# Start-up rescheduling: first pair's h split shared between Pool and Vector, last two start q tiles moved behind the first scores, filler matmuls on the tensor engine

A Trainium2 kernel in raw Bass, reviewed for correctness before it was run.

## The reference

~~~python
import numpy as np
import jax
import jax.numpy as jnp
def _softmax(x, axis=-1):
    return jax.nn.softmax(x, axis=axis)
def _gelu(x):
    return jax.nn.gelu(x, approximate=True)
def _silu(x):
    return jax.nn.silu(x)
def _sigmoid(x):
    return jax.nn.sigmoid(x)
def _layernorm(x, axis=-1, eps=1e-5):
    m = jnp.mean(x, axis=axis, keepdims=True)
    v = jnp.var(x, axis=axis, keepdims=True)
    return (x - m) / jnp.sqrt(v + eps)
def _scatter_add(tgt, idx, src, axis=0):
    return tgt.at[idx].add(src)
def _segment_sum(src, seg, n):
    return jax.ops.segment_sum(src, seg, n)
kernel_name = 'mk_conv_seq_d1_conv_nhwc512_d904c1'
def setup_inputs(seed: int = 0):
    np.random.seed(seed)
    _w = jnp.asarray
    def _rec_inputs():
        import jax
        import jax.numpy as jnp
        _gk = jax.random.key(seed)
        x = 7.22e-05 + 1 * jax.random.normal(jax.random.fold_in(_gk, 1), (16, 32, 32, 512), jnp.float32)
        return x
    x = _rec_inputs()
    def _L0_conv_setup():
        import jax, jax.numpy as jnp
        import numpy as np
        N_HEADS = 8
        GROUPS = 32
        EPS = 1e-06
        def _group_norm(x, scale, bias):
            B, T, C = x.shape
            xg = x.reshape(B, T, GROUPS, C // GROUPS)
            mean = xg.mean(axis=(1, 3), keepdims=True)
            var = xg.var(axis=(1, 3), keepdims=True)
            xg = (xg - mean) * jax.lax.rsqrt(var + EPS)
            return xg.reshape(B, T, C) * scale + bias
        def _qkv_attention(qkv):
            bs, length, width = qkv.shape
            ch = width // (3 * N_HEADS)
            q, k, v = jnp.split(qkv, 3, axis=-1)
            scale = 1.0 / np.sqrt(np.sqrt(ch))
            q = (q * scale).reshape(bs * N_HEADS, length, ch)
            k = (k * scale).reshape(bs * N_HEADS, length, ch)
            v = v.reshape(bs * N_HEADS, length, ch)
            weight = jnp.einsum('btc,bsc->bts', q, k)
            weight = jax.nn.softmax(weight.astype(jnp.float32), axis=-1).astype(qkv.dtype)
            a = jnp.einsum('bts,bsc->btc', weight, v)
            return a.reshape(bs, length, -1)
        key = jax.random.key(seed)
        ks = jax.random.split(key, 4)
        B, H, W, C = (16, 32, 32, 512)
        x = jax.random.normal(ks[0], (B, H, W, C), dtype=jnp.float32)
        norm_scale = jnp.ones((C,), dtype=jnp.float32)
        norm_bias = jnp.zeros((C,), dtype=jnp.float32)
        qkv_w = jax.random.normal(ks[1], (C, 3 * C), dtype=jnp.float32) / np.sqrt(C)
        qkv_b = jax.random.normal(ks[2], (3 * C,), dtype=jnp.float32) * 0.02
        proj_w = jax.random.normal(ks[3], (C, C), dtype=jnp.float32) / np.sqrt(C)
        proj_b = jnp.zeros((C,), dtype=jnp.float32)
        return {'x': x, 'norm_scale': norm_scale, 'norm_bias': norm_bias, 'qkv_w': qkv_w, 'qkv_b': qkv_b, 'proj_w': proj_w, 'proj_b': proj_b}
    _L0_conv_all = _L0_conv_setup()
    _L0_conv_in = {k: v for k, v in _L0_conv_all.items() if k in ('norm_scale', 'norm_bias', 'qkv_w', 'qkv_b', 'proj_w', 'proj_b', )}
    del _L0_conv_all
    return {
        "x": x,
        "L0_conv_norm_scale": _L0_conv_in["norm_scale"],
        "L0_conv_norm_bias": _L0_conv_in["norm_bias"],
        "L0_conv_qkv_w": _L0_conv_in["qkv_w"],
        "L0_conv_qkv_b": _L0_conv_in["qkv_b"],
        "L0_conv_proj_w": _L0_conv_in["proj_w"],
        "L0_conv_proj_b": _L0_conv_in["proj_b"],
    }
def reference(x, L0_conv_norm_scale, L0_conv_norm_bias, L0_conv_qkv_w, L0_conv_qkv_b, L0_conv_proj_w, L0_conv_proj_b):
    import jax
    import jax.numpy as jnp
    def _L0_conv_ref(x, norm_scale, norm_bias, qkv_w, qkv_b, proj_w, proj_b):
        import jax, jax.numpy as jnp
        import numpy as np
        N_HEADS = 8
        GROUPS = 32
        EPS = 1e-06
        def _group_norm(x, scale, bias):
            B, T, C = x.shape
            xg = x.reshape(B, T, GROUPS, C // GROUPS)
            mean = xg.mean(axis=(1, 3), keepdims=True)
            var = xg.var(axis=(1, 3), keepdims=True)
            xg = (xg - mean) * jax.lax.rsqrt(var + EPS)
            return xg.reshape(B, T, C) * scale + bias
        def _qkv_attention(qkv):
            bs, length, width = qkv.shape
            ch = width // (3 * N_HEADS)
            q, k, v = jnp.split(qkv, 3, axis=-1)
            scale = 1.0 / np.sqrt(np.sqrt(ch))
            q = (q * scale).reshape(bs * N_HEADS, length, ch)
            k = (k * scale).reshape(bs * N_HEADS, length, ch)
            v = v.reshape(bs * N_HEADS, length, ch)
            weight = jnp.einsum('btc,bsc->bts', q, k)
            weight = jax.nn.softmax(weight.astype(jnp.float32), axis=-1).astype(qkv.dtype)
            a = jnp.einsum('bts,bsc->btc', weight, v)
            return a.reshape(bs, length, -1)
        b = x.shape[0]
        spatial = x.shape[1:-1]
        c = x.shape[-1]
        xf = x.reshape(b, -1, c)
        h = _group_norm(xf, norm_scale, norm_bias)
        qkv = h @ qkv_w + qkv_b
        h = _qkv_attention(qkv)
        h = h @ proj_w + proj_b
        return (xf + h).reshape(b, *spatial, c)
    def _gn(v, G=32, eps=1e-5):
        B_, H_, W_, C_ = v.shape
        g = v.reshape(B_, H_, W_, G, C_ // G)
        m = jnp.mean(g, axis=(1, 2, 4), keepdims=True)
        s = jnp.var(g, axis=(1, 2, 4), keepdims=True)
        return ((g - m) / jnp.sqrt(s + eps)).reshape(v.shape)
    def _ln_c(v, eps=1e-6):
        m = jnp.mean(v, axis=-1, keepdims=True)
        s = jnp.var(v, axis=-1, keepdims=True)
        return (v - m) / jnp.sqrt(s + eps)
    def _ln_t(v, eps=1e-5):
        m = jnp.mean(v, axis=-1, keepdims=True)
        s = jnp.var(v, axis=-1, keepdims=True)
        return (v - m) / jnp.sqrt(s + eps)
    def _to_tokens(v):
        B_, H_, W_, C_ = v.shape
        return v.reshape(B_, H_ * W_, C_)
    def _from_tokens(t, like):
        return t.reshape(like.shape)
    x = _L0_conv_ref(x, L0_conv_norm_scale, L0_conv_norm_bias, L0_conv_qkv_w, L0_conv_qkv_b, L0_conv_proj_w, L0_conv_proj_b)
    return x
_drawn_inputs = setup_inputs
def setup_inputs(seed=0):
    import zlib
    import numpy as np
    out = dict(_drawn_inputs(seed))
    spreads = {'L0_conv_norm_scale': (1.0, 0.6),
     'L0_conv_norm_bias': (0.0, 0.1),
     'L0_conv_proj_b': (0.0, 0.1)}
    factors = {'L0_conv_qkv_b': 8.0}
    for name, (base, spread) in spreads.items():
        noise = np.random.default_rng([zlib.crc32(name.encode()), seed]).standard_normal(out[name].shape)
        drawn = base * np.exp(spread * noise) if base else spread * noise
        out[name] = jnp.asarray(drawn.astype(out[name].dtype))
    for name, factor in factors.items():
        out[name] = (out[name] * factor).astype(out[name].dtype)
    return out
~~~

## The kernel before

This version passed the check below.

~~~python
from contextlib import ExitStack
import concourse.bass as bass
from concourse import mybir
F32 = mybir.dt.float32
F32R = mybir.dt.float32r
ALU = mybir.AluOpType
ACT = mybir.ActivationFunctionType
AX = mybir.AxisListType
P = 128
BATCHES, TOKENS, C = 16, 1024, 512
BLOCKS = TOKENS // P
CH = 64
CHUNKS = C // CH
NPOS = P * CHUNKS
KT = C // P
GROUP = C // 32
EPS = 1e-6
SPB = BLOCKS * CHUNKS
N_SLOTS = BATCHES * SPB
N_BLOCKS = BATCHES * BLOCKS
N_HALVES = 2 * N_BLOCKS
N_PAIRS = N_BLOCKS // 2
PPB = BLOCKS // 2
Q = 32
QUADS = P // Q
HALF = 4
LOAD_AT = {42: (0, 2), 54: (1, 2), 58: (2, 2), 6: (3, 1), 10: (4, 1), 22: (5, 1), 26: (6, 1), 38: (7, 1)}
TURN_AT = {52: (0, 2), 56: (1, 2), 4: (2, 1), 8: (3, 1), 20: (4, 1), 24: (5, 1), 36: (6, 1), 40: (7, 1)}
STAT_AT = {56: (0, 2), 60: (1, 2), 8: (2, 1), 12: (3, 1), 24: (4, 1), 28: (5, 1), 36: (6, 1), 40: (7, 1)}
AGGREGATE_SLOT = 40
GROUP_MEAN_SLOT = 44
GROUP_VAR_SLOT = 46
LARGE = {0: [("v", 0), ("v", 1)], 4: [("proj", 0), ("qk", 0), ("qk", 1)],
         8: [("qk", 2), ("qk", 3), ("qk", 4), ("qk", 5)], 12: [("qk", 6), ("proj", 1), ("qk", 7)]}
QK_TILES = [0, 1, 4, 5, 2, 3, 6, 7]
START_TILES = [4, 5, 6, 7, 0, 1, 2, 3]
SMALL_BEFORE = 2
MOVE_LAG = 4
SPREAD_LAG = 8
ATTEND_LAG = 10
EVAC_LAG = 12
def within(n, count):
    return 0 <= n < count
def before_start(b):
    return b == -1
def at_least(engine, sem, count):
    if count > 0:
        engine.wait_ge(sem, count)
def group_product(k):
    return {GROUP_MEAN_SLOT: 0, GROUP_VAR_SLOT: 1}.get(k)
def ring_of(i, parity):
    return 1 + parity if i else 0
def both_of(parity):
    return slice(0, 2) if parity == 0 else slice(0, 3, 2)
def attention_block(nc, x, norm_scale, norm_bias, qkv_w, qkv_b, proj_w, proj_b, out):
    x_t = x.rearrange("b h w c -> b (h w) c").rearrange("b (n t) c -> b n t c", t=P)
    out_t = out.rearrange("b h w c -> b (h w) c").rearrange("b (n t) c -> b n t c", t=P)
    with ExitStack() as ctx:
        def sb(name, shape, dt=F32):
            return ctx.enter_context(nc.sbuf_tensor(name, shape, dt))
        def ps(name, shape):
            return ctx.enter_context(nc.psum_tensor(name, shape, F32))
        def sem(name):
            return ctx.enter_context(nc.semaphore(name))
        w_hi = sb("w_hi", [P, KT, 3 * C], F32R)
        w_lo = sb("w_lo", [P, KT, 3 * C], F32R)
        pw_hi = sb("pw_hi", [P, KT, C], F32R)
        pw_lo = sb("pw_lo", [P, KT, C], F32R)
        xt_sb = sb("xt_sb", [P, PPB, KT, 2 * P])
        h_hi = sb("h_hi", [P, KT, 2 * P], F32R)
        h_lo = sb("h_lo", [P, KT, 2 * P], F32R)
        x_res = sb("x_res", [P, C])
        x_next = sb("x_next", [P, C])
        q_hi = [sb(f"qh_{n}", [P, 3, CHUNKS // 2, P], F32R) for n in "eo"]
        q_lo = [sb(f"ql_{n}", [P, 3, CHUNKS // 2, P], F32R) for n in "eo"]
        k_hi = sb("kh", [P, 3, CHUNKS // 2, P], F32R)
        k_lo = sb("kl", [P, 3, CHUNKS // 2, P], F32R)
        v_sb = sb("v", [P, 3, C])
        staged = [sb(f"staged{i}", [P, 2, 2 * P]) for i in range(2)]
        probs = [sb(f"probs{i}", [P, NPOS]) for i in range(2)]
        turned = [sb(f"turned{i}", [P, QUADS, HALF * CHUNKS * Q]) for i in range(2)]
        probs_t = [sb(f"probs_t{i}", [P, QUADS, HALF * CHUNKS * Q]) for i in range(2)]
        attn_hi = sb("attn_hi", [P, 2, 2 * P], F32R)
        attn_lo = sb("attn_lo", [P, 2, 2 * P], F32R)
        attn = sb("attn", [P, 2 * P])
        v_bias = sb("v_bias", [P, C])
        p_bias = sb("p_bias", [P, C])
        ident = sb("ident", [P, P])
        group_avg = sb("group_avg", [P, P])
        qk_bias = sb("qk_bias", [P, 2 * KT])
        n_scale = sb("n_scale", [P, KT])
        n_bias = sb("n_bias", [P, KT])
        bn = sb("bn", [P, KT, BLOCKS, 6])
        mv = sb("mv", [P, KT, 2])
        gmv = sb("gmv", [P, KT, 2])
        dmean = sb("dmean", [P, KT])
        dsq = sb("dsq", [P, KT])
        gvar = sb("gvar", [P, KT])
        rstd = sb("rstd", [P, KT])
        mean_a = sb("mean_a", [P, KT])
        half_neg = sb("half_neg", [P, KT])
        x_mul = sb("x_mul", [P, KT])
        x_add = sb("x_add", [P, KT])
        neg_max = sb("neg_max", [P, 4])
        row_sum = sb("row_sum", [P, 2, HALF])
        inv_sum = sb("inv_sum", [P, 2, HALF])
        inv_wide = sb("inv_wide", [P, HALF * CH])
        w_stage = [probs_t[t // 2][:, :, :].rearrange("p a f -> p (a f)")[:, (t % 2) * 3 * C:(t % 2 + 1) * 3 * C]
                   for t in range(KT)]
        pw_stage = [probs_t[t // 2][:, :, :].rearrange("p a f -> p (a f)")[:, 6 * C + (t % 2) * C:6 * C + (t % 2 + 1) * C]
                    for t in range(KT)]
        x_start = [turned[0][:, n, :] for n in range(PPB)]
        s_ps = [ps(f"s_ps{i}", [P, NPOS]) for i in range(2)]
        c_ps = [ps(f"c_ps{i}", [P, C]) for i in range(2)]
        pv_ps = [ps(f"pv_ps{i}", [P, 2, 2 * P]) for i in range(2)]
        w_loaded = [sem(f"w_loaded{i}") for i in range(3)]
        pw_loaded = sem("pw_loaded")
        const_loaded = sem("const_loaded")
        wide_loaded = sem("wide_loaded")
        const_made = sem("const_made")
        w_rounded = sem("w_rounded")
        w_ready = sem("w_ready")
        bias_scaled = sem("bias_scaled")
        pool_chain = sem("pool_chain")
        x_loaded = sem("x_loaded")
        stored = sem("stored")
        x_start_loaded = [sem(f"x_start_loaded{i}") for i in range(PPB)]
        xs_loaded = sem("xs_loaded")
        xt_turned = sem("xt_turned")
        bn_done = sem("bn_done")
        aggregated = sem("aggregated")
        mean_off = sem("mean_off")
        group_full = sem("group_full")
        group_taken = sem("group_taken")
        affine_ready = sem("affine_ready")
        xt_normed = sem("xt_normed")
        h_rounded = sem("h_rounded")
        h_split = sem("h_split")
        affine_step = sem("affine_step")
        residual_ready = sem("residual_ready")
        qk_full = sem("qk_full")
        qk_staged = sem("qk_staged")
        qk_rounded = sem("qk_rounded")
        qk_ready = sem("qk_ready")
        v_full = sem("v_full")
        v_ready = sem("v_ready")
        scores_full = sem("scores_full")
        max_ready = sem("max_ready")
        probs_ready = sem("probs_ready")
        probs_turned = sem("probs_turned")
        moved = [[sem(f"moved{i}{n}") for n in range(QUADS)] for i in range(2)]
        inv_ready = sem("inv_ready")
        inv_widened = sem("inv_widened")
        inv_full = sem("inv_full")
        inv_taken = sem("inv_taken")
        pv_done = sem("pv_done")
        attn_scaled = sem("attn_scaled")
        attn_rounded = sem("attn_rounded")
        attn_ready = sem("attn_ready")
        proj_full = sem("proj_full")
        out_ready = sem("out_ready")
        def attended_pair(b, k):
            return PPB * b + k // 16
        def made_pair(b, k):
            return PPB * b + k // 16 + 1
        def qk_tile(b, n):
            return START_TILES[n] if before_start(b) else QK_TILES[n]
        def proj_block(b, k, n):
            return BLOCKS * b + 2 * (k // 16) - 2 + n
        def xt_pair(b, k):
            return PPB * b + k // 16 + 2
        def half_at(b, k, lag):
            return 2 * BLOCKS * b + (k - lag) // HALF
        def moved_count(half):
            return 64 * (half // 2 + 1)
        units = [(k, i) for k in range(0, SPB, HALF) for i in range(len(LARGE[k % 16]))]
        small_ps = s_ps[0][:, 0:C]
        def bank(k, i):
            return c_ps[units.index((k, i)) % 2]
        def emptied(b, k, i):
            kind, n = LARGE[k % 16][i]
            if kind == "proj":
                h = proj_block(b, k, n)
                return within(h, N_BLOCKS), out_ready, h + 1
            if kind == "qk":
                g = made_pair(b, k)
                return within(g, N_PAIRS), qk_staged, 2 * KT * g + n + 1
            g = attended_pair(b, k)
            return within(g, N_PAIRS), v_ready, 2 * g + n + 1
        def await_bank(pe, b, k, i):
            at = units.index((k, i))
            for back in range(2, 2 * len(units) + 1, 2):
                bb = b + (at - back) // len(units)
                if bb < -1:
                    return
                exists, taken, count = emptied(bb, *units[(at - back) % len(units)])
                if exists:
                    pe.wait_ge(taken, count)
                    return
        def group_product_taken(b, k):
            return group_taken, 2 * (b + 1) + group_product(k) + 1
        def batches(slot):
            for b in range(-1, BATCHES):
                for k in range(SPB):
                    slot(b, k)
            for k in range(16):
                slot(BATCHES, k)
        def in_steps(step):
            return lambda b, k: step(b, k) if k % 2 == 0 else None
        def load_x_start(queue, n):
            for z in range(QUADS):
                tiles = x_t[0, 2 * n:2 * n + 2, :, P * z:P * (z + 1)].rearrange("n (a i) c -> i (n a) c", i=Q)
                queue.dma_start(x_start[n][Q * z:Q * (z + 1), :].rearrange("p (m c) -> p m c", c=P), tiles
                                ).then_inc(x_start_loaded[n], 16)
        block = ctx.enter_context(nc.Block())
        @block.sync
        def _(sp):
            def load_weight_rows(sp, part, t):
                cols = slice(part * C, (part + 1) * C)
                for z in range(QUADS):
                    rows = qkv_w[P * z + Q * t:P * z + Q * (t + 1), cols]
                    sp.dma_start(w_stage[t][Q * z:Q * (z + 1), cols], rows).then_inc(w_loaded[part], 16)
            for n in range(2):
                load_x_start(sp, n)
            for part in (1, 0, 2):
                for t in range(KT):
                    load_weight_rows(sp, part, t)
            for t in range(KT):
                sp.dma_start(pw_stage[t], proj_w[t * P:(t + 1) * P, :]).then_inc(pw_loaded, 16)
            def load_x_tile(nb, u):
                if 0 < nb < BATCHES:
                    at_least(sp, xt_turned, BLOCKS * nb + u)
                    for z in range(QUADS):
                        part = x_t[nb, u, :, P * z:P * (z + 1)].rearrange("(a i) c -> i a c", i=Q)
                        sp.dma_start(x_next[Q * z:Q * (z + 1), :].rearrange("p (a c) -> p a c", a=QUADS), part
                                     ).then_inc(xs_loaded, 16)
            def move_half(b, k):
                n = (k - MOVE_LAG) // HALF
                half = 2 * BLOCKS * b + n
                if not within(half, N_HALVES):
                    return
                at_least(sp, probs_turned, HALF * half + HALF)
                at_least(sp, pv_done, half - 1)
                for step in range(QUADS):
                    for a in range(QUADS):
                        to = (a + step) % QUADS
                        sp.dma_start(probs_t[n % 2][Q * to:Q * (to + 1), a, :],
                                     turned[n % 2][Q * a:Q * (a + 1), to, :]).then_inc(moved[n % 2][to], 16)
            def slot(b, k):
                if k % HALF == MOVE_LAG % HALF:
                    move_half(b, k)
                if k in LOAD_AT:
                    load_x_tile(b + LOAD_AT[k][1], LOAD_AT[k][0])
            batches(slot)
            sp.wait_ge(stored, 16 * N_BLOCKS)
        @block.tensor
        def _(pe):
            def scores(b, k):
                s = SPB * b + k
                g, i, c, parity = PPB * b + k // 16, (k // 8) % 2, k % 8, (k // 16) % 2
                at = ring_of(i, parity)
                if g == 0 and i == 0:
                    pe.wait_ge(qk_ready, START_TILES.index(c // 2) + 1)
                elif k % 16 == 0:
                    pe.wait_ge(qk_ready, 2 * KT * (g + 1))
                if within(s - 2, N_SLOTS):
                    pe.wait_ge(probs_ready, s - 1)
                if group_product(k - 2) is not None and within(b + 1, BATCHES):
                    pe.wait_ge(*group_product_taken(b, k - 2))
                for n, (q, keys) in enumerate(((q_hi, k_hi), (q_hi, k_lo), (q_lo, k_hi))):
                    for par, rows in enumerate((slice(0, CH), slice(CH, P))):
                        last = nc.tensor.matmul(s_ps[k % 2][:, par * C:(par + 1) * C], q[c % 2][rows, at, c // 2, :],
                                                keys[rows, at, :, :].rearrange("p j t -> p (j t)"),
                                                start=(n == 0), stop=(n == 2))
                last.then_inc(scores_full, 1)
            def spread_inverse(b, k):
                n = (k - SPREAD_LAG) // HALF
                half, side = 2 * BLOCKS * b + n, n % 2
                pe.wait_ge(inv_widened, half + 1)
                at_least(pe, attn_scaled, half - 1)
                for u in range(2):
                    last = nc.tensor.transpose(pv_ps[side][:, 1, u * P:(u + 1) * P], inv_wide[:, u * P:(u + 1) * P],
                                               ident[:, :])
                last.then_inc(inv_full, 1)
            def attend(b, k):
                n = (k - ATTEND_LAG) // HALF
                half, side = 2 * BLOCKS * b + n, n % 2
                i, parity = (n // 2) % 2, (n // 4) % 2
                for quad in range(QUADS):
                    pe.wait_ge(moved[n % 2][quad], 64 * (BLOCKS * b + n // 2 + 1))
                if n % 4 == 0:
                    pe.wait_ge(v_ready, 2 * (PPB * b + n // 4) + 1)
                if n % 4 == 2:
                    pe.wait_ge(v_ready, 2 * (PPB * b + n // 4) + 2)
                for kt in range(8):
                    chunk = 2 * (kt % 4) + kt // 4
                    for par in range(2):
                        p_t = probs_t[n % 2][:, :, :].rearrange("p a (u r k i) -> p r k u a i", u=2, r=2, k=CHUNKS)
                        last = nc.tensor.matmul(
                            pv_ps[side][CH * par:CH * (par + 1), 0, :],
                            v_sb[:, ring_of(i, parity), CH * chunk:CH * (chunk + 1)],
                            p_t[:, par, kt, :, :, :],
                            start=(kt == 0), stop=(kt == 7))
                last.then_inc(pv_done, 1)
            def project(b, k, i, n):
                h, c = proj_block(b, k, n), bank(k, i)
                if not within(h, N_BLOCKS):
                    return
                if h == 0:
                    pe.wait_ge(w_ready, 3 + KT)
                pe.wait_ge(attn_ready, 2 * h + 2)
                await_bank(pe, b, k, i)
                for j in range(KT):
                    a_hi = attn_hi[:, j // 2, (j % 2) * P:(j % 2 + 1) * P]
                    a_lo = attn_lo[:, j // 2, (j % 2) * P:(j % 2 + 1) * P]
                    nc.tensor.matmul(c[:, :], a_hi, pw_hi[:, j, :], start=(j == 0), stop=False)
                    nc.tensor.matmul(c[:, :], a_hi, pw_lo[:, j, :], start=False, stop=False)
                    last = nc.tensor.matmul(c[:, :], a_lo, pw_hi[:, j, :], start=False, stop=(j == KT - 1))
                last.then_inc(proj_full, 1)
            def make_qk(b, k, i, n):
                g, c, tile = made_pair(b, k), bank(k, i), qk_tile(b, n)
                if not within(g, N_PAIRS):
                    return
                if before_start(b) and n == 0:
                    pe.wait_ge(w_ready, 1)
                if before_start(b) and n == KT:
                    pe.wait_ge(w_ready, 2)
                await_bank(pe, b, k, i)
                for t in range(KT):
                    if n == 0 and t % 2 == 0:
                        pe.wait_ge(h_split, 2 * g + t // 2 + 1)
                    wh, wl = (w[:, t, tile * P:(tile + 1) * P] for w in (w_hi, w_lo))
                    nc.tensor.matmul(c[:, 0:2 * P], wh, h_hi[:, t, :], start=(t == 0), stop=False)
                    nc.tensor.matmul(c[:, 0:2 * P], wh, h_lo[:, t, :], start=False, stop=False)
                    last = nc.tensor.matmul(c[:, 0:2 * P], wl, h_hi[:, t, :], start=False, stop=(t == KT - 1))
                last.then_inc(qk_full, 1)
            def make_v(b, k, i, n):
                if not within(attended_pair(b, k), N_PAIRS):
                    return
                c = bank(k, i)
                if attended_pair(b, k) == 0 and n == 0:
                    pe.wait_ge(w_ready, 3)
                await_bank(pe, b, k, i)
                for t in range(KT):
                    hh, hl = (h[:, t, n * P:(n + 1) * P] for h in (h_hi, h_lo))
                    nc.tensor.matmul(c[:, :], hh, w_hi[:, t, 2 * C:3 * C], start=(t == 0), stop=False)
                    nc.tensor.matmul(c[:, :], hh, w_lo[:, t, 2 * C:3 * C], start=False, stop=False)
                    last = nc.tensor.matmul(c[:, :], hl, w_hi[:, t, 2 * C:3 * C], start=False, stop=(t == KT - 1))
                last.then_inc(v_full, 1)
            def average_groups(b, k):
                n = group_product(k)
                if n is None or not within(b + 1, BATCHES):
                    return
                if not before_start(b):
                    pe.wait_ge(probs_ready, SPB * b + k + 1)
                pe.wait_ge(aggregated, 2 * (b + 1) + n + 1)
                src = mv[:, :, :].rearrange("p t s -> p (t s)") if n == 0 else dsq[:, :]
                nc.tensor.matmul(small_ps[:, 0:(2 - n) * KT], group_avg[:, :], src,
                                 start=True, stop=True).then_inc(group_full, 1)
            make = {"v": make_v, "qk": make_qk, "proj": project}
            def step(b, k):
                s = SPB * b + k
                if within(s, N_SLOTS):
                    scores(b, k)
                    scores(b, k + 1)
                if k % HALF == 0:
                    if within(s - SPREAD_LAG, N_SLOTS):
                        spread_inverse(b, k)
                    for i, (kind, n) in enumerate(LARGE[k % 16]):
                        if i == SMALL_BEFORE:
                            average_groups(b, k)
                        make[kind](b, k, i, n)
                else:
                    if within(s - ATTEND_LAG, N_SLOTS):
                        attend(b, k)
                    average_groups(b, k)
            pe.wait_ge(const_made, 2)
            batches(in_steps(step))
        @block.scalar
        def _(act):
            def softmax_exp(b, k):
                s = SPB * b + k
                act.wait_ge(max_ready, s + 1)
                nc.scalar.activation(probs[k % 2][:, :], s_ps[k % 2][:, :], ACT.Exp,
                                     bias=neg_max[:, k % 4:k % 4 + 1],
                                     accum_out=row_sum[:, (k // HALF) % 2, k % HALF:k % HALF + 1]
                                     ).then_inc(probs_ready, 1)
            def stage_qk(b, k, i):
                n = LARGE[k % 16][i][1]
                g, c, tile = made_pair(b, k), bank(k, i), qk_tile(b, n)
                if not within(g, N_PAIRS):
                    return
                act.wait_ge(qk_full, 2 * KT * g + n + 1)
                if before_start(b) and n == 0:
                    act.wait_ge(bias_scaled, 1)
                at_least(act, qk_ready, 2 * KT * g + n - 1)
                if tile >= KT:
                    nc.scalar.activation(staged[n % 2][:, 0, :], c[:, 0:2 * P], ACT.Identity,
                                         bias=qk_bias[:, tile:tile + 1]).then_inc(qk_staged, 1)
                    return
                for par, of in enumerate((slice(0, CH), slice(CH, P))):
                    for to in (slice(0, CH), slice(CH, P)):
                        last = nc.scalar.activation(staged[n % 2][to, par, :], c[of, 0:2 * P], ACT.Identity,
                                                    bias=qk_bias[of, tile:tile + 1])
                last.then_inc(qk_staged, 1)
            def store(b, n):
                h = BLOCKS * b + n
                if within(h, N_BLOCKS):
                    act.wait_ge(out_ready, h + 1)
                    act.dma_start(out_t[h // BLOCKS, h % BLOCKS], x_res[:, :]).then_inc(stored, 16)
            def load_residual(b, n):
                h = BLOCKS * b + n
                if within(h, N_BLOCKS):
                    at_least(act, stored, 16 * h)
                    act.dma_start(x_res[:, :], x_t[b + n // BLOCKS, n % BLOCKS]).then_inc(x_loaded, 16)
            def norm_x(b, k, n):
                if k == 3 * 16:
                    act.wait_ge(affine_ready, b + 2)
                for ct in (2 * n, 2 * n + 1):
                    x_ct = xt_sb[:, (k // 16 + 1) % PPB, ct, :]
                    last = nc.scalar.activation(x_ct, x_ct, ACT.Identity,
                                                bias=x_add[:, ct:ct + 1], scale=x_mul[:, ct:ct + 1])
                last.then_inc(xt_normed, 1)
            def take_inverse(b, k):
                n = (k - EVAC_LAG) // HALF
                half, side = 2 * BLOCKS * b + n, n % 2
                act.wait_ge(pv_done, half + 1)
                at_least(act, attn_ready, half)
                nc.scalar.copy(attn[:, :], pv_ps[side][:, 1, :]).then_inc(inv_taken, 1)
            def round_qkv_weights(part):
                act.wait_ge(w_loaded[part], 16 * KT * QUADS)
                cols = slice(part * C, (part + 1) * C)
                for t in range(KT):
                    nc.scalar.activation(w_hi[:, t, cols], w_stage[t][:, cols], ACT.Identity,
                                         scale=CH ** -0.5 if part == 1 else 1.0).then_inc(w_rounded, 1)
            def round_proj_weights():
                act.wait_ge(pw_loaded, 16 * KT)
                for t in range(KT):
                    nc.scalar.copy(pw_hi[:, t, :], pw_stage[t]).then_inc(w_rounded, 1)
            def step(b, k):
                s = SPB * b + k
                if k % HALF == EVAC_LAG % HALF and within(s - EVAC_LAG, N_SLOTS):
                    take_inverse(b, k)
                if within(s, N_SLOTS):
                    softmax_exp(b, k)
                if k % 16 == 8:
                    stage_qk(b, k, 0)
                if within(s, N_SLOTS):
                    softmax_exp(b, k + 1)
                if k % 16 == 0:
                    load_residual(b, 2 * (k // 16) - 2)
                if k % 16 == 8:
                    load_residual(b, 2 * (k // 16) - 1)
                if k % 16 == 12:
                    stage_qk(b, k, 0)
                if k % 16 == 4:
                    stage_qk(b, k, 1)
                if k % 16 == 4 or k % 16 == 12:
                    stage_qk(b, k, 2)
                if k % 16 == 8:
                    stage_qk(b, k, 1)
                    stage_qk(b, k, 2)
                    stage_qk(b, k, 3)
                if k % 16 == 6:
                    store(b, 2 * (k // 16) - 2)
                if k % 16 == 14:
                    store(b, 2 * (k // 16) - 1)
                if k % 16 == 0 and within(made_pair(b, k), N_PAIRS):
                    norm_x(b, k, 0)
                    norm_x(b, k, 1)
                if before_start(b) and k == GROUP_VAR_SLOT:
                    round_qkv_weights(1)
                    round_qkv_weights(0)
                if before_start(b) and k == GROUP_VAR_SLOT + 4:
                    round_qkv_weights(2)
                if b == 0 and k == 0:
                    round_proj_weights()
            for n in range(2, PPB):
                load_x_start(act, n)
            with nc.allow_non_contiguous_dma("vectors to the partitions, once"):
                for vector, row in ((n_scale, norm_scale), (n_bias, norm_bias)):
                    for z in range(QUADS):
                        act.dma_start(vector[Q * z:Q * (z + 1), :], row[P * z:P * (z + 1)].rearrange("(t j) -> j t", j=Q)
                                      ).then_inc(const_loaded, 16)
                act.dma_start(qk_bias[:, :], qkv_b[0:2 * C].rearrange("(j p) -> p j", p=P)).then_inc(const_loaded, 16)
            for bias, row in ((v_bias, qkv_b[2 * C:3 * C]), (p_bias, proj_b)):
                act.dma_start(bias[:, :], row.rearrange("(a n) -> a n", a=1).broadcast_to([P, C])).then_inc(wide_loaded, 16)
            batches(in_steps(step))
        @block.vector
        def _(dve):
            def split_qkv_weights(part):
                cols, scale = slice(part * C, (part + 1) * C), CH ** -0.5 if part == 1 else 1.0
                for t in range(KT):
                    dve.wait_ge(w_rounded, KT * (1, 0, 2)[part] + t + 1)
                    last = nc.vector.scalar_tensor_tensor(w_lo[:, t, cols], w_stage[t][:, cols], scale,
                                                          w_hi[:, t, cols].bitcast(F32), ALU.mult, ALU.subtract)
                last.then_inc(w_ready, 1)
            def split_proj_weights():
                for t in range(KT):
                    dve.wait_ge(w_rounded, 3 * KT + t + 1)
                    nc.vector.tensor_tensor(pw_lo[:, t, :], pw_stage[t], pw_hi[:, t, :].bitcast(F32),
                                            ALU.subtract).then_inc(w_ready, 1)
            def scale_bias():
                dve.wait_ge(const_loaded, 16 * 9)
                nc.vector.tensor_scalar(qk_bias[:, KT:2 * KT], qk_bias[:, KT:2 * KT], CH ** -0.5, None,
                                        ALU.mult).then_inc(bias_scaled, 1)
            def turn_x(nb, u):
                if not within(nb, BATCHES):
                    return
                if nb == 0:
                    dve.wait_ge(x_start_loaded[u // 2], 16 * QUADS)
                    tile = x_start[u // 2][:, u % 2 * C:(u % 2 + 1) * C]
                else:
                    dve.wait_ge(xs_loaded, 16 * QUADS * (BLOCKS * (nb - 1) + u + 1))
                    tile = x_next[:, :]
                if u % 2 == 0:
                    at_least(dve, h_split, 2 * (PPB * (nb - 1) + u // 2 + 1))
                dst = xt_sb[:, u // 2, :, u % 2 * P:(u % 2 + 1) * P].rearrange("p k (a i) -> p k a i", i=Q)
                nc.vector.transpose(dst, tile.rearrange("p (a k j) -> p k a j", a=QUADS, k=KT)).then_inc(xt_turned, 1)
            def turn(b, k):
                t = SPB * b + k
                n, i = k // HALF, k % HALF
                half = 2 * BLOCKS * b + n
                dve.wait_ge(probs_ready, t + 1)
                if i == 0 and within(half - 2, N_HALVES):
                    for quad in range(QUADS):
                        dve.wait_ge(moved[n % 2][quad], 64 * (BLOCKS * b + n // 2))
                dst = turned[n % 2][:, :, :].rearrange("p b (s k i) -> p s k b i", s=HALF, k=CHUNKS)[:, i, :, :, :]
                nc.vector.transpose(dst, probs[k % 2][:, :].rearrange("p (k b j) -> p k b j", k=CHUNKS, b=QUADS)
                                    ).then_inc(probs_turned, 1)
            def invert(b, k):
                n = k // HALF
                half = 2 * BLOCKS * b + n
                at_least(dve, inv_widened, half - 1)
                nc.vector.reciprocal(inv_sum[:, n % 2, :], row_sum[:, n % 2, :]).then_inc(inv_ready, 1)
            def scale_attn(b, k):
                n = (k - EVAC_LAG) // HALF
                half, side = 2 * BLOCKS * b + n, n % 2
                dve.wait_ge(inv_taken, half + 1)
                nc.vector.tensor_tensor(attn[:, :], pv_ps[side][:, 0, :], attn[:, :], ALU.mult).then_inc(attn_scaled, 1)
            def largest(b, k):
                dve.wait_ge(scores_full, SPB * b + k + 1)
                nc.vector.tensor_reduce(neg_max[:, k % 4:k % 4 + 1], s_ps[k % 2][:, :], AX.X, ALU.max,
                                        negate=True).then_inc(max_ready, 1)
            def take_v(b, k, i):
                n, g, parity = LARGE[k % 16][i][1], attended_pair(b, k), (k // 16) % 2
                if not within(g, N_PAIRS):
                    return
                dve.wait_ge(v_full, 2 * g + n + 1)
                if g == 0 and n == 0:
                    dve.wait_ge(wide_loaded, 16 * 2)
                if n == 0 and within(g - 1, N_PAIRS):
                    dve.wait_ge(pv_done, 4 * (g - 1) + 2)
                if n == 1 and within(g - 2, N_PAIRS):
                    dve.wait_ge(pv_done, 4 * (g - 1))
                nc.vector.tensor_tensor(v_sb[:, ring_of(n, parity), :], bank(k, i)[:, :], v_bias[:, :],
                                        ALU.add).then_inc(v_ready, 1)
            def take_proj(b, k, i):
                h = proj_block(b, k, LARGE[k % 16][i][1])
                if not within(h, N_BLOCKS):
                    return
                dve.wait_ge(proj_full, h + 1)
                dve.wait_ge(residual_ready, h + 1)
                nc.vector.tensor_tensor(x_res[:, :], bank(k, i)[:, :], x_res[:, :], ALU.add).then_inc(out_ready, 1)
            def step(b, k):
                s = SPB * b + k
                if within(s, N_SLOTS):
                    largest(b, k)
                    largest(b, k + 1)
                if k % HALF == EVAC_LAG % HALF and within(s - EVAC_LAG, N_SLOTS):
                    scale_attn(b, k)
                if within(s, N_SLOTS):
                    turn(b, k)
                if k % 16 == 0:
                    take_v(b, k, 0)
                if k % 16 == 4:
                    take_proj(b, k, 0)
                if b == 0 and k == 2:
                    split_proj_weights()
                if within(s, N_SLOTS):
                    turn(b, k + 1)
                if k % 16 == 0:
                    take_v(b, k, 1)
                if k % 16 == 12:
                    take_proj(b, k, 1)
                if k % HALF == HALF - 2 and within(s, N_SLOTS):
                    invert(b, k)
                statistics(b, k)
                if before_start(b) and k == GROUP_VAR_SLOT:
                    scale_bias()
                    split_qkv_weights(1)
                    split_qkv_weights(0)
                if before_start(b) and k == GROUP_VAR_SLOT + 4:
                    split_qkv_weights(2)
            def take_statistics(nb, u):
                if not within(nb, BATCHES):
                    return
                dve.wait_ge(xt_turned, BLOCKS * nb + u + 1)
                if u == 0:
                    at_least(dve, aggregated, 2 * nb)
                for t in range(KT):
                    last = nc.vector.bn_stats(bn[:, t, u, :], xt_sb[:, u // 2, t, u % 2 * P:(u % 2 + 1) * P])
                last.then_inc(bn_done, 1)
            def statistics(b, k):
                if before_start(b) and k == 0:
                    for u in range(2):
                        turn_x(0, u)
                    for u in range(2):
                        take_statistics(0, u)
                if k in TURN_AT:
                    turn_x(b + TURN_AT[k][1], TURN_AT[k][0])
                if k in STAT_AT:
                    take_statistics(b + STAT_AT[k][1], STAT_AT[k][0])
                if not within(b + 1, BATCHES):
                    return
                nb = b + 1
                if k == AGGREGATE_SLOT:
                    at_least(dve, bn_done, BLOCKS * (nb + 1))
                    for t in range(KT):
                        last = nc.vector.bn_aggr(mv[:, t, :], bn[:, t, :, :].rearrange("p u s -> p (u s)"))
                    last.then_inc(aggregated, 1)
                if k == GROUP_MEAN_SLOT:
                    dve.wait_ge(group_full, 2 * nb + 1)
                    at_least(dve, affine_ready, nb)
                    nc.vector.tensor_copy(gmv[:, :, :].rearrange("p t s -> p (t s)"), small_ps[:, 0:2 * KT]).then_inc(group_taken, 1)
                    dve.wait_ge(group_taken, 2 * nb + 1)
                    nc.vector.tensor_tensor(dmean[:, :], mv[:, :, 0], gmv[:, :, 0], ALU.subtract).then_inc(mean_off, 1)
                    dve.wait_ge(mean_off, nb + 1)
                    nc.vector.tensor_tensor(dsq[:, :], dmean[:, :], dmean[:, :], ALU.mult).then_inc(aggregated, 1)
                if k == GROUP_VAR_SLOT:
                    dve.wait_ge(group_full, 2 * nb + 2)
                    nc.vector.scalar_tensor_tensor(gvar[:, :], small_ps[:, 0:KT], EPS, gmv[:, :, 1],
                                                   ALU.add, ALU.add).then_inc(group_taken, 1)
            batches(in_steps(step))
        @block.gpsimd
        def _(pool):
            nc.gpsimd.memset(ident[:, :], 0.0).then_inc(pool_chain, 1)
            nc.gpsimd.memset(group_avg[:, :], 1.0 / GROUP).then_inc(pool_chain, 1)
            nc.gpsimd.memset(half_neg[:, :], -0.5).then_inc(pool_chain, 1)
            pool.wait_ge(pool_chain, 3)
            nc.gpsimd.affine_select(out=ident[:, :], in_=ident[:, :], compare_op=ALU.not_equal, fill=1.0, base=0,
                                    pattern=[[-1, P]], channel_multiplier=1).then_inc(const_made, 1)
            groups = group_avg[:, :].rearrange("p (g c) -> p g c", c=GROUP)
            nc.gpsimd.affine_select(out=groups, in_=groups, compare_op=ALU.is_ge, fill=0.0, base=0,
                                    pattern=[[-GROUP, P // GROUP], [0, GROUP]], channel_multiplier=1).then_inc(pool_chain, 1)
            pool.wait_ge(pool_chain, 4)
            nc.gpsimd.affine_select(out=groups, in_=groups, compare_op=ALU.is_ge, fill=0.0, base=GROUP - 1,
                                    pattern=[[GROUP, P // GROUP], [0, GROUP]], channel_multiplier=-1).then_inc(const_made, 1)
            pool.wait_ge(const_loaded, 16 * 9)
            def split_h(b, k):
                g = made_pair(b, k)
                at_least(pool, v_full, 2 * g)
                for n in range(2):
                    part = slice(2 * n, 2 * n + 2)
                    h = xt_sb[:, (k // 16 + 1) % PPB, part, :]
                    at_least(pool, xt_normed, 2 * g + n + 1)
                    nc.gpsimd.tensor_copy(h_hi[:, part, :], h).then_inc(h_rounded, 1)
                    pool.wait_ge(h_rounded, 2 * g + n + 1)
                    nc.gpsimd.tensor_tensor(h_lo[:, part, :], h, h_hi[:, part, :].bitcast(F32),
                                            ALU.subtract).then_inc(h_split, 1)
            def split_qk(b, k, n):
                g, both, tile = made_pair(b, k), both_of((k // 16 + 1) % 2), qk_tile(b, n)
                j = tile % KT
                if not within(g, N_PAIRS):
                    return
                done = 2 * KT * g + n
                def src(par):
                    return staged[n % 2][:, par, :].rearrange("p (i t) -> p i t", i=2)
                at_least(pool, qk_staged, done + 1)
                if tile < KT:
                    for par in range(2):
                        last = nc.gpsimd.tensor_copy(q_hi[par][:, both, j, :], src(par))
                else:
                    last = nc.gpsimd.tensor_copy(k_hi[:, both, j, :], src(0))
                last.then_inc(qk_rounded, 1)
                at_least(pool, qk_rounded, done + 1)
                if tile < KT:
                    for par in range(2):
                        last = nc.gpsimd.tensor_tensor(q_lo[par][:, both, j, :], src(par),
                                                       q_hi[par][:, both, j, :].bitcast(F32), ALU.subtract)
                else:
                    last = nc.gpsimd.tensor_tensor(k_lo[:, both, j, :], src(0),
                                                   k_hi[:, both, j, :].bitcast(F32), ALU.subtract)
                last.then_inc(qk_ready, 1)
            def split_attn(b, n):
                half, side = 2 * BLOCKS * b + n, n % 2
                if not within(half, N_HALVES):
                    return
                at_least(pool, attn_scaled, half + 1)
                at_least(pool, proj_full, BLOCKS * b + n // 2)
                nc.gpsimd.tensor_copy(attn_hi[:, side, :], attn[:, :]).then_inc(attn_rounded, 1)
                pool.wait_ge(attn_rounded, half + 1)
                nc.gpsimd.tensor_tensor(attn_lo[:, side, :], attn[:, :], attn_hi[:, side, :].bitcast(F32),
                                        ALU.subtract).then_inc(attn_ready, 1)
            def widen_inverse(b, k):
                n = k // HALF
                half = 2 * BLOCKS * b + n
                if not within(half, N_HALVES):
                    return
                at_least(pool, inv_ready, half + 1)
                at_least(pool, inv_full, half)
                sums = inv_sum[:, n % 2, :].rearrange("p (s a) -> p s a", a=1).broadcast_to([P, HALF, CH])
                nc.gpsimd.tensor_copy(inv_wide[:, :].rearrange("p (s c) -> p s c", s=HALF), sums).then_inc(inv_widened, 1)
            def add_bias(b, n):
                h = BLOCKS * b + n
                if not within(h, N_BLOCKS):
                    return
                at_least(pool, x_loaded, 16 * (h + 1))
                if h == 0:
                    pool.wait_ge(wide_loaded, 16 * 2)
                nc.gpsimd.tensor_tensor(x_res[:, :], x_res[:, :], p_bias[:, :], ALU.add).then_inc(residual_ready, 1)
            def affine(b):
                nb = b + 1
                pool.wait_ge(group_taken, 2 * nb + 2)
                nc.gpsimd.tensor_tensor(rstd[:, :], gvar[:, :], half_neg[:, :], ALU.pow).then_inc(affine_step, 1)
                at_least(pool, xt_normed, 2 * PPB * nb)
                pool.wait_ge(affine_step, 3 * nb + 1)
                nc.gpsimd.tensor_tensor(x_mul[:, :], rstd[:, :], n_scale[:, :], ALU.mult).then_inc(affine_step, 1)
                pool.wait_ge(affine_step, 3 * nb + 2)
                nc.gpsimd.tensor_tensor(mean_a[:, :], gmv[:, :, 0], x_mul[:, :], ALU.mult).then_inc(affine_step, 1)
                pool.wait_ge(affine_step, 3 * nb + 3)
                nc.gpsimd.tensor_tensor(x_add[:, :], n_bias[:, :], mean_a[:, :], ALU.subtract).then_inc(affine_ready, 1)
            def four_slots(b, k):
                m, pair = k % 16, k // 16
                if m == 4:
                    add_bias(b, 2 * pair - 2)
                if m == 12:
                    add_bias(b, 2 * pair - 1)
                if m == 12:
                    split_qk(b, k, LARGE[m][0][1])
                if m == 8:
                    split_qk(b, k, LARGE[m][0][1])
                    split_qk(b, k, LARGE[m][1][1])
                split_attn(b, (k - EVAC_LAG) // HALF)
                if m == 0 and within(made_pair(b, k), N_PAIRS):
                    split_h(b, k)
                if m == 4:
                    split_qk(b, k, LARGE[m][1][1])
                if m == 4 or m == 12:
                    split_qk(b, k, LARGE[m][2][1])
                if m == 8:
                    split_qk(b, k, LARGE[m][2][1])
                    split_qk(b, k, LARGE[m][3][1])
                widen_inverse(b, k)
                if k == GROUP_MEAN_SLOT and within(b + 1, BATCHES):
                    affine(b)
            batches(lambda b, k: four_slots(b, k) if k % HALF == 0 else None)
_INS = ["x", "L0_conv_norm_scale", "L0_conv_norm_bias", "L0_conv_qkv_w", "L0_conv_qkv_b", "L0_conv_proj_w",
        "L0_conv_proj_b"]
def kernel(**inputs):
    import numpy as np
    import concourse.bacc as bacc
    from concourse.bass_utils import run_bass_kernel_spmd
    nc = bacc.Bacc("TRN2", target_bir_lowering=False, num_devices=1, dynamic_dma_scratch_size=1024)
    arrays, args = {}, []
    for name in _INS:
        a = np.ascontiguousarray(inputs[name])
        arrays[f"in_{name}"] = a
        args.append(nc.dram_tensor(f"in_{name}", a.shape, F32, kind="ExternalInput").ap())
    result = nc.dram_tensor("result", arrays["in_x"].shape, F32, kind="ExternalOutput").ap()
    attention_block(nc, *args, result)
    run = run_bass_kernel_spmd(nc, [arrays], core_ids=[0])
    return run.results[0]["result"]
~~~

## The change

The change shortens the start of the kernel, before the steady pipeline is full. The Vector engine rounds and splits channel tiles 2 and 3 of the first token pair while Pool does tiles 0 and 1. The last two start q tiles (n = 6 and 7) are made and staged after the first two score slots, because those slots need only the first q tile. A short run of identity matmuls after the group averages keeps the tensor engine busy until the first real products.

~~~diff
--- before.py
+++ after.py
@@ -135,8 +135,10 @@
         affine_ready = sem("affine_ready")
         xt_normed = sem("xt_normed")
         h_rounded = sem("h_rounded")
         h_split = sem("h_split")
+        h_start_rounded = sem("h_start_rounded")
+        h_start_split = sem("h_start_split")
         affine_step = sem("affine_step")
         residual_ready = sem("residual_ready")
         qk_full = sem("qk_full")
         qk_staged = sem("qk_staged")
@@ -326,8 +328,10 @@
                 if before_start(b) and n == KT:
                     pe.wait_ge(w_ready, 2)
                 await_bank(pe, b, k, i)
                 for t in range(KT):
+                    if g == 0 and n == 0 and t == 2:
+                        pe.wait_ge(h_start_split, 1)
                     if n == 0 and t % 2 == 0:
                         pe.wait_ge(h_split, 2 * g + t // 2 + 1)
                     wh, wl = (w[:, t, tile * P:(tile + 1) * P] for w in (w_hi, w_lo))
                     nc.tensor.matmul(c[:, 0:2 * P], wh, h_hi[:, t, :], start=(t == 0), stop=False)
@@ -356,25 +360,35 @@
                 pe.wait_ge(aggregated, 2 * (b + 1) + n + 1)
                 src = mv[:, :, :].rearrange("p t s -> p (t s)") if n == 0 else dsq[:, :]
                 nc.tensor.matmul(small_ps[:, 0:(2 - n) * KT], group_avg[:, :], src,
                                  start=True, stop=True).then_inc(group_full, 1)
+            def keep_running():
+                for n in range(14):
+                    nc.tensor.matmul(c_ps[0][:, 0:P], ident[:, :], ident[:, :], start=True, stop=True)
             make = {"v": make_v, "qk": make_qk, "proj": project}
+            def large_products(b, k):
+                for i, (kind, n) in enumerate(LARGE[k % 16]):
+                    if i == SMALL_BEFORE:
+                        average_groups(b, k)
+                    make[kind](b, k, i, n)
             def step(b, k):
                 s = SPB * b + k
                 if within(s, N_SLOTS):
                     scores(b, k)
                     scores(b, k + 1)
                 if k % HALF == 0:
                     if within(s - SPREAD_LAG, N_SLOTS):
                         spread_inverse(b, k)
-                    for i, (kind, n) in enumerate(LARGE[k % 16]):
-                        if i == SMALL_BEFORE:
-                            average_groups(b, k)
-                        make[kind](b, k, i, n)
+                    if b == 0 and k == 0:
+                        large_products(-1, SPB - HALF)
+                    if not before_start(b) or k < SPB - HALF:
+                        large_products(b, k)
                 else:
                     if within(s - ATTEND_LAG, N_SLOTS):
                         attend(b, k)
                     average_groups(b, k)
+                    if before_start(b) and k == GROUP_VAR_SLOT:
+                        keep_running()
             pe.wait_ge(const_made, 2)
             batches(in_steps(step))
         @block.scalar
         def _(act):
@@ -450,13 +464,16 @@
                 if k % 16 == 0:
                     load_residual(b, 2 * (k // 16) - 2)
                 if k % 16 == 8:
                     load_residual(b, 2 * (k // 16) - 1)
-                if k % 16 == 12:
+                if b == 0 and k == 0:
+                    stage_qk(-1, SPB - HALF, 0)
+                    stage_qk(-1, SPB - HALF, 2)
+                if k % 16 == 12 and not (before_start(b) and k == SPB - HALF):
                     stage_qk(b, k, 0)
+                    stage_qk(b, k, 2)
                 if k % 16 == 4:
                     stage_qk(b, k, 1)
-                if k % 16 == 4 or k % 16 == 12:
                     stage_qk(b, k, 2)
                 if k % 16 == 8:
                     stage_qk(b, k, 1)
                     stage_qk(b, k, 2)
@@ -494,8 +511,16 @@
                     dve.wait_ge(w_rounded, KT * (1, 0, 2)[part] + t + 1)
                     last = nc.vector.scalar_tensor_tensor(w_lo[:, t, cols], w_stage[t][:, cols], scale,
                                                           w_hi[:, t, cols].bitcast(F32), ALU.mult, ALU.subtract)
                 last.then_inc(w_ready, 1)
+            def split_start_h():
+                part = slice(2, 4)
+                h = xt_sb[:, 0, part, :]
+                dve.wait_ge(xt_normed, 2)
+                nc.vector.tensor_copy(h_hi[:, part, :], h).then_inc(h_start_rounded, 1)
+                dve.wait_ge(h_start_rounded, 1)
+                nc.vector.tensor_tensor(h_lo[:, part, :], h, h_hi[:, part, :].bitcast(F32),
+                                        ALU.subtract).then_inc(h_start_split, 1)
             def split_proj_weights():
                 for t in range(KT):
                     dve.wait_ge(w_rounded, 3 * KT + t + 1)
                     nc.vector.tensor_tensor(pw_lo[:, t, :], pw_stage[t], pw_hi[:, t, :].bitcast(F32),
@@ -588,8 +613,9 @@
                 statistics(b, k)
                 if before_start(b) and k == GROUP_VAR_SLOT:
                     scale_bias()
                     split_qkv_weights(1)
+                    split_start_h()
                     split_qkv_weights(0)
                 if before_start(b) and k == GROUP_VAR_SLOT + 4:
                     split_qkv_weights(2)
             def take_statistics(nb, u):
@@ -649,16 +675,17 @@
             pool.wait_ge(const_loaded, 16 * 9)
             def split_h(b, k):
                 g = made_pair(b, k)
                 at_least(pool, v_full, 2 * g)
-                for n in range(2):
+                halves = 1 if g == 0 else 2
+                for n in range(halves):
                     part = slice(2 * n, 2 * n + 2)
                     h = xt_sb[:, (k // 16 + 1) % PPB, part, :]
                     at_least(pool, xt_normed, 2 * g + n + 1)
-                    nc.gpsimd.tensor_copy(h_hi[:, part, :], h).then_inc(h_rounded, 1)
+                    nc.gpsimd.tensor_copy(h_hi[:, part, :], h).then_inc(h_rounded, 2 // halves)
                     pool.wait_ge(h_rounded, 2 * g + n + 1)
                     nc.gpsimd.tensor_tensor(h_lo[:, part, :], h, h_hi[:, part, :].bitcast(F32),
-                                            ALU.subtract).then_inc(h_split, 1)
+                                            ALU.subtract).then_inc(h_split, 2 // halves)
             def split_qk(b, k, n):
                 g, both, tile = made_pair(b, k), both_of((k // 16 + 1) % 2), qk_tile(b, n)
                 j = tile % KT
                 if not within(g, N_PAIRS):
~~~

## The check

The check is the build for the chip, then a run in the instruction-level simulator with its race detector on. The run must end, and the outputs must be finite and agree with the reference within bounds. The ways it can end:

A. it passes
B. a data race: two accesses to the same memory (SBUF, PSUM or DRAM) that nothing orders, a PSUM bank conflict among them
C. a semaphore race: a wait that different increments can meet, or an increment or clear that is not ordered with a wait and can change what the wait sees
D. deadlock or hang: instructions wait on each other for ever, whether the build finds the cycle, the simulator stops, or the run times out
E. NaN or inf turns up in an output or on the way
F. wrong values: finite, but they differ from the reference by more than the check allows
G. a read of memory that was never written or still holds another tile's data, or an access out of bounds
H. the build refuses the kernel: no space, an operand or instruction that the hardware rules do not allow, or a check of the builder such as low-precision accumulation
I. the chip stops the program with an error

## The review, before the run

**Split of h for pair 0.** Pool now runs one half with `halves = 1`. `h_rounded` and `h_split` therefore go from 0 to 2 in one increment.
- Pool waits `h_rounded >= 1`. PE waits `h_split` 1 and 2, and Vector's `turn_x(1, 0)` waits 2. Only that increment can meet any of them.
- For pair 1 the counts resume at 3 and 4, as before.
- PE reads tiles 2 and 3 only after `pe.wait_ge(h_start_split, 1)`.
- Vector's read of its own `h_hi` follows `dve.wait_ge(h_start_rounded, 1)`.
- Pool's next write of `h_hi[:, 2:4]` waits `v_full >= 2`. That comes from PE products that already waited on `h_start_split`.

**Increment of 2 on a compute instruction.** The Trainium skill's main page speaks of compute semaphores incrementing by 1. `then_inc` takes a count, and no code shown refuses 2, so a small build risk remains.

**Reuse of `xt_sb` pair 0.** This place deserves the least trust. At b=-1, k=52, `turn_x(1, 0)` overwrites `xt_sb[:, 0, :, 0:128]`.
- Its wait `h_split >= 2` used to cover all of pair 0; now it covers only Pool's half.
- ACT's in-place norm is still covered, because Vector itself waited `xt_normed >= 2`.
- Vector's `tensor_copy` read is covered by the `h_start_rounded` wait.
- The last `tensor_tensor` read of `h` has no semaphore path to `turn_x(1, 0)`; only Vector's program order separates them.
- This is a write after a read on one in-order engine, with eight weight-split instructions between. The hazard measured on the skill's VectorE page is read-after-write, which one intervening op removes.
- `turn_x(1, 1)` is ordered anyway, through `xt_turned`, the SP load and `xs_loaded`.

**Deadlock at k=46–48.** Vector stops in `split_start_h` for `xt_normed >= 2`. ACT reaches `norm_x` after rounding weight parts 1 and 0, which need only DMAs, and after `affine_ready >= 1`. Pool's `affine` needs `group_taken >= 2`, and Vector posts both in `statistics` before the split. There is no cycle.

**Moved products.** At (0,0) PE issues scores 0 and 1, which need `qk_ready >= 5`. Pool reaches 6 at (-1,56).
- q tile n=6 is unit 45, `c_ps[1]`, and waits `qk_staged >= 5`.
- n=7 is unit 47, the same bank, and waits 7. ACT posts 7 at (0,0) after exp 0 and 1, whose scores already precede these products.
- v0 is in `c_ps[0]` and waits `qk_staged >= 6`. v1 is in `c_ps[1]` and waits 8.
- ACT's staging waits `qk_ready` 5 and 6, both posted at (-1,56).
- Pool sits at (-1,60) for `qk_staged` 7 and 8. Nothing needed sooner lies behind it.
- Vector's `take_v` follows both `largest` calls, so exp is not starved.
- Scores 4 and 6 wait `qk_ready` 7 and 8 and so see tiles 2 and 3.

Each moved unit is issued once. PE skips k=60 at b=-1, and ACT excludes it with `not (before_start(b) and k == SPB - HALF)`. The regrouped `stage_qk` branches still give indices 1 and 2 at 4, all four at 8, and 0 and 2 at 12. Both calls pass b=-1, so `qk_tile` picks `START_TILES`.

**`keep_running`.** The 14 matmuls write `c_ps[0][:, 0:P]`, each with start and stop. `ident` is covered by `const_made >= 2`. The first later user is q/k tile n=1 (unit 40, same bank), which opens with start=True. The skill's TensorE page says matmuls complete in program order. No other engine touches the bank in between.

**Checked and safe.** The start tile order puts all four k tiles before q tile 0, so the first scores read complete keys. The `staged` buffers alternate correctly across n=4..7. `average_groups` still runs once per product. Shapes are [128, 2, 256] throughout the new split. There are two more semaphores, below the 256 on the core, of which some are reserved.

**Numerics.** The new split does the same rounding and subtraction on another engine. Vector already writes float32r tiles.

A 0.74, B 0.11, C 0.02, D 0.03, E 0.01, F 0.02, G 0.01, H 0.05, I 0.01

Forecast: A

## The result

The version failed with a data race.

~~~text
RaceCondition: Single-core race (core 0)
WRITE(xt_sb) without proper synchronization with prior op READ(xt_sb) which is DVE instruction #55, but this WRITE is only synchronized with DVE instructions through #54.
Prior Instruction I-35252 : DVE TensorTensor wait:S[h_start_rounded]>=1 out=[dt.float32r@h_lo_set+512:[[1024, 128], [1, 512]]] in=[dt.float32@xt_sb_set+512:[[4096, 128], [1, 512]], dt.float32@h_hi_set+512:[[1024, 128], [1, 512]]] op=AluOpType.subtract  update:S[h_start_split]++1
Current Instruction I-35271 : DVE StreamTranspose wait:S[h_split]>=2 out=[dt.float32@xt_sb_set:[[4096, 128], [256, 4], [1, 128]]] in=[dt.float32@x_next_set:[[512, 128], [32, 4], [128, 4], [1, 32]]]  update:S[xt_turned]++1
~~~

## The repair

A later version passed the same check. Against the failing version:

~~~diff
--- before.py
+++ after.py
@@ -538,6 +538,8 @@
                 else:
                     dve.wait_ge(xs_loaded, 16 * QUADS * (BLOCKS * (nb - 1) + u + 1))
                     tile = x_next[:, :]
+                if nb == 1 and u == 0:
+                    dve.wait_ge(h_start_split, 1)
                 if u % 2 == 0:
                     at_least(dve, h_split, 2 * (PPB * (nb - 1) + u // 2 + 1))
                 dst = xt_sb[:, u // 2, :, u % 2 * P:(u % 2 + 1) * P].rearrange("p k (a i) -> p k a i", i=Q)
~~~

## Why

The fault is a write after a read on one engine. The read is the subtraction in the new `split_start_h`, and the write is the first transpose of the next image into the same pair's part of `xt_sb`.

**The read.** `split_start_h` takes `h = xt_sb[:, 0, part, :]` with `part = slice(2, 4)`. That is elements 512 to 1023 of each partition's row. Its `tensor_copy` posts `h_start_rounded`, which Vector waits for. Its `tensor_tensor` posts `h_start_split`. In the failing version only PE waits for that semaphore.

**The write.** At b=-1, k=52, `TURN_AT` gives `(0, 2)`, so the call is `turn_x(1, 0)`. Its destination is `xt_sb[:, 0, :, 0:128]`, printed by the tool as `[[4096, 128], [256, 4], [1, 128]]`. Channel tiles 2 and 3 of that pattern are elements 512–639 and 768–895, which lie inside the bytes the subtraction reads.

**Why the old wait no longer covers it.** `turn_x(1, 0)` waits `h_split` for 2*(4*0 + 0 + 1) = 2, as the message shows. Before the change Pool reached 2 only after subtracting both halves, so the count meant that every split read of pair 0 was over. Now `halves = 1` for g = 0, and one increment of `2 // halves` = 2 follows Pool's half alone. The number was kept while the reads it stood for shrank. PE received a new wait to make up for this; `turn_x` did not.

**The tool's numbers.** Counting Vector's compute instructions from the start:
- turning and measuring image 0 takes 8 transposes and 32 `bn_stats`, 40 in all;
- 4 `bn_aggr` make 44, three more at the group-mean slot make 47, and one at the group-variance slot makes 48;
- `scale_bias` is 49, and the four splits of weight part 1 end at 53;
- the `tensor_copy` is 54 and the `tensor_tensor` is 55.

This matches the message: the write "is only synchronized with DVE instructions through #54", and the unordered read is "DVE instruction #55". The wait on `h_start_rounded` accounts for #54.

No other wait reaches #55. The eight weight splits that follow wait only on ACT's `w_rounded`. The x load waits `xt_turned >= 8`, which an earlier transpose posts. Pool's path to `h_split` sees Vector only as far as `group_taken`.

**The repair.** `if nb == 1 and u == 0:` selects exactly this call, and `dve.wait_ge(h_start_split, 1)` waits for the subtraction itself. Only #55 raises that semaphore, so the wait proves that the read is over. This is a real ordering and does not merely silence the checker. It cannot deadlock, because #55 lies earlier in Vector's own program. `turn_x(1, 1)` comes after that wait on the same engine.

The repair leaves the moved products, the regrouped `stage_qk` calls, `keep_running` and the increment of 2 as they were. That version passed, so none of them had to change. Whether Pool could instead post the second `h_split` count after observing `h_start_split` is not run.

## On a chip

Probably only the checker objects: the Trainium skill's "VectorE: DVE Perf Modes" page reports a hazard between consecutive Vector ops that was measured for reads after writes and that one intervening op removes, and here eight Vector instructions stand between the read and the later write. That page gives no measurement for a write after a read, and no chip run is shown.

## The review in hindsight

The review found the exact pair of instructions and named the place as the one deserving least trust. It wrote that the last read "has no semaphore path to `turn_x(1, 0)`; only Vector's program order separates them", then gave B 0.11 and forecast A.

The step that went wrong is "This is a write after a read on one in-order engine, with eight weight-split instructions between." The sentence is true, but it answers a question about the silicon, while the check includes a race detector. The review did not ask whether the detector accepts Vector's program order as ordering.

The code argued against that. `take_statistics` has `at_least(dve, aggregated, 2 * nb)` before it overwrites `bn`, which Vector's own `bn_aggr` read. That is a same-engine write after a read, guarded by a semaphore that Vector itself raises. The missing counterpart in `turn_x` was therefore the fault.

The rest of the tracing, on the moved products and the counts, agrees with the repaired version passing.

## What to carry to other kernels

When part of a producer's work moves to another engine, list every waiter on the old semaphore, those that guard reuse of the source buffer included, and check that each is also ordered after the moved work. Keeping the count equal, as the increment of 2 does here, hides that the count now stands for less work. In this run the race detector did not take Vector's program order as ordering: the later write needed a wait that covers the earlier read's completion, even with other Vector instructions in between. This was not seen for every engine: the matmuls of `keep_running` overwrite each other with no wait, and the repaired version passed with them.
